# A change to a kernel

A Trainium2 kernel in raw Bass. Each change is traced through the code before it is run; then its result is given, and at the end why.

## The inputs

The reference program's inputs, by name, type and shape:

~~~text
x: float32 [6250, 256]
src: int32 [106250]
dst: int32 [106250]
node_type_24: int32 [6250]
L0_gnn_emb: float32 [24, 256]
L0_gnn_le_W1: float32 [1024, 512]
L0_gnn_le_b1: float32 [1024]
L0_gnn_ln_g: float32 [1024]
L0_gnn_ln_b: float32 [1024]
L0_gnn_le_W2: float32 [256, 1024]
L0_gnn_le_b2: float32 [256]
L0_gnn_W1: float32 [256, 256]
L0_gnn_al1: float32 [4, 64]
L0_gnn_ar1: float32 [4, 64]
L0_gnn_b1: float32 [256]
L0_gnn_W2: float32 [256, 256]
L0_gnn_al2: float32 [4, 64]
L0_gnn_ar2: float32 [4, 64]
L0_gnn_b2: float32 [256]
L0_ffn_W_fx: float32 [256, 512]
L0_ffn_b_fx: float32 [512]
L0_ffn_W_x: float32 [256, 512]
L0_ffn_b_x: float32 [512]
L0_ffn_W_slice: float32 [64, 64]
L0_ffn_b_slice: float32 [64]
L0_ffn_W_q: float32 [64, 64]
L0_ffn_W_k: float32 [64, 64]
L0_ffn_W_v: float32 [64, 64]
L0_ffn_W_out: float32 [512, 256]
L0_ffn_b_out: float32 [256]
L0_ffn_temperature: float32 [1, 8, 1, 1]
~~~

## The kernel

This version passes the check below. Parts that the changes do not touch are left out, as marked.

~~~python
from contextlib import ExitStack
import concourse.bass as bass
from concourse import mybir
ALU = mybir.AluOpType
ACT = mybir.ActivationFunctionType
AX = mybir.AxisListType
F32 = mybir.dt.float32
BF16 = mybir.dt.bfloat16
# ... lines 9 to 14 stand in the diff
CLASSES = 24
FF = 1024
NT = -(-N // P)
TAIL = N - (NT - 1) * P
TPB = 32
BP = TPB * HEADS
ET = 832
EP = ET * P
NB = ET // TPB
PAIRS = NB // 2
DUOS = TPB // 2
DUOS_HELD = 4
EPP = EP // P
ROW = D + 2 * HEADS
NW = NT * P + P
BIG = 1e30
LN_EPS = 1e-5
SLOPE = 0.2
# ... lines 33 to 38 stand in the diff
    def sem(self, name):
        return self.ctx.enter_context(self.nc.semaphore(name))
    def sb(self, name, shape, dt=F32):
        return self.ctx.enter_context(self.nc.sbuf_tensor(name, shape, dt))
def sems(nc, ctx, *names):
# ... lines 44 to 49 stand in the diff
    for j in range(-4, 1):
        step(j, j % 4)
    with eng.Fori(0, (NT - 5) // 4) as k:
# ... lines 53 to 56 left out
def by_four(eng, step):
    with eng.Fori(0, NT // 4) as k:
# ... lines 59 to 63 left out
def constants_and_weights(c):
    nc, d = c.nc, c.d
    with ExitStack() as ctx:
        def sb(name, shape, dt=F32):
            return ctx.enter_context(nc.sbuf_tensor(name, shape, dt))
# ... lines 69 to 71 left out
        table = sb("table", [96, FF])
# ... lines 73 to 95 left out
        (dst_in, src_in, seq_in, table_in, fold_in, late_in, attn_in, emb_in, pool_done, v_step, p_step, a_step,
         zeroed, equal) = sems(
# ... lines 98 to 102 left out
        PE = ["base", "lasts", "rel0", "rel4", "src0", "src4", "table", "attn1", "attn2",
              "fused0", "fused1", "fused2", "fused3", "fused4", "fused5", "fused6", "fused7", "bias1"]
# ... lines 105 to 107 left out
        def edges_of(t, n, eng, done):
            eng.dma_start(t[:, 0:WHOLE, :], d[n][0:WHOLE * P, :].rearrange("(g p) e -> p g e", p=P)).then_inc(done, 16)
            eng.dma_start(t[0:LEFT, WHOLE, :], d[n][WHOLE * P:ET, :]).then_inc(done, 16)
        with nc.Block(no_gpsimd_drain=True) as block:
            @block.sync
            def _(sp):
# ... lines 114 to 138 left out
            def _(act):
                edges_of(src_i, "src", act, src_in)
                act.wait_ge(pool_done, 2)
                with nc.allow_non_contiguous_dma(reason="short vectors"):
                    for i in range(2):
                        for j, a in enumerate(("al", "ar")):
                            for u in range(2):
                                to = attn[i][u * HID:(u + 1) * HID].rearrange("p k a -> p (k a)")
                                at = HEADS * j + u
# ... lines 148 to 150 left out
                    act.dma_start(seq[:], bass.AP(dst_at.tensor, dst_at.offset, [[EPP, P], [1, EPP + 1]])).then_inc(seq_in, 16)
# ... lines 152 to 154 left out
                A(c.base_bc[:, 512:ET], pm[3][:, 0:ET - 512], ACT.Copy).then_inc(a_step, 1)
                act.wait_ge(p_step, pe_at["lasts"])
                A(ends[:, 1:513], pm[4][0:HEADS, :], ACT.Copy)
                A(ends[:, 513:ET + 1], pm[5][0:HEADS, 0:ET - 512], ACT.Copy).then_inc(a_step, 1)
                act.wait_ge(p_step, pe_at["rel0"])
                A(c.rel[:, 0:512], pm[7][:], ACT.Copy).then_inc(a_step, 1)
                act.wait_ge(p_step, pe_at["rel4"])
                A(c.rel[:, 512:ET], pm[1][:, 0:ET - 512], ACT.Copy).then_inc(a_step, 1)
                for k in range(8):
                    act.wait_ge(p_step, pe_at[f"fused{k}"])
                    A(c.fused[:, k, :], pm[4 + k % 2][:, 0:ROW], ACT.Copy).then_inc(a_step, 1)
                act.wait_ge(p_step, pe_at["bias1"])
                A(c.bias1[:], pm[6][:, 0:ROW], ACT.Copy).then_inc(a_step, 1)
            @block.gpsimd
            def _(pool):
# ... lines 170 to 193 left out
            def _(dve):
# ... lines 195 to 246 left out
                for to, e in ((same[:, 0, :], 0), (c.single[:], 1)):
                    V.tensor_tensor(to, c.base_bc[0:HEADS, :], ends[:, e:e + ET], ALU.is_equal).then_inc(equal, 1)
# ... lines 249 to 270 left out
            def _(pe):
                M, T = nc.tensor.matmul, nc.tensor.transpose
# ... lines 273 to 275 left out
                for t, at, m in ((firsts, 2, P), (lasts, 4, HEADS)):
                    pe.wait_ge(v_step, v_at["firsts" if at == 2 else "lasts"])
# ... lines 278 to 281 left out
                for t, banks, after in ((rel_f, (7, 1), "rel"), (src_f, (6, 0), "src")):
                    pe.wait_ge(v_step, v_at[after])
                    for half in range(2):
                        for g in range(4 * half, min(7, 4 * half + 4)):
                            rows = min(P, ET - g * P)
# ... lines 287 to 317 left out
def encode(c):
    nc, d = c.nc, c.d
    with ExitStack() as ctx:
        def sb(name, shape, dt=F32):
            return ctx.enter_context(nc.sbuf_tensor(name, shape, dt))
# ... lines 323 to 329 left out
        fe = [sb(f"fe{i}", [P, ROW]) for i in range(2)]
# ... lines 331 to 334 left out
        rows = [sb(f"rows{i}", [P, P], I32) for i in range(2)]
# ... lines 336 to 342 left out
        in_ = sems(nc, ctx, "x_in0", "x_in1")
        stored = sems(nc, ctx, "fe_stored0", "fe_stored1")
        scattered = sems(nc, ctx, "er_scattered0", "er_scattered1")
        found = sems(nc, ctx, "rows_in0", "rows_in1")
        (chain, xn_ready, hot_ready, z_half, xT_done, xT_ready, z_done, var_x, std_x, var_z, std_z, scale_z, zn_ready,
         zT_done, yT_ready, fe_done, fe_ready, tile_ready, start_ready) = sems(
# ... lines 349 to 351 left out
        free_x, counted, zeroed = sems(nc, ctx, "free_x", "counted", "zeroed2")
        with nc.Block(no_gpsimd_drain=True) as block:
            @block.sync
            def _(sp):
                def store(j, q):
                    sp.wait_ge(fe_ready, j + 1)
                    sp.dma_start(d["table1"][bass.ds(j * P, P), :], fe[q][:]).then_inc(stored[q], 16)
                def load(j, q, n=P):
                    sp.wait_ge(free_x, j + 1)
                    sp.dma_start(x[q][0:n, :], d["x"][bass.ds(j * P, n), :]).then_inc(in_[q], 16)
                    at = d["labels"]
                    sp.dma_start(lab[q][:], at[bass.ds(j * P, P)].unsqueeze(0).broadcast_to([96, P])).then_inc(in_[q], 16)
# ... lines 364 to 368 left out
                for o in range(0, flat, 2048):
                    w = min(2048, flat - o)
                    sp.dma_start(v[:, o:o + w], c.acc[:, 0, 0:w]).then_inc(zeroed, 16)
# ... lines 372 to 385 left out
            def _(pool):
                def fetch(j, q):
                    pool.wait_ge(tile_ready, j + 1)
                    pool.nop(nofuse=True)
                    nc.gpsimd.indirect_dma_start(
                        out=rows[q][:], out_offset=None, in_=d["dst"],
                        in_offset=bass.IndirectOffsetOnAxis(ap=tile_i[q][:], axis=0)).then_inc(found[q], 16)
                def scatter(j, q, n=P):
                    pool.wait_ge(fe_ready, j + 1)
                    pool.wait_ge(start_ready, j + 1)
                    pool.nop(nofuse=True)
                    nc.gpsimd.indirect_dma_start(
                        out=d["er_start1"], out_offset=bass.IndirectOffsetOnAxis(ap=start_i[q][0:n, :], axis=0),
                        in_=fe[q][0:n, D + HEADS:ROW], in_offset=None).then_inc(scattered[q], 16)
# ... lines 400 to 410 left out
                for q in range(2):
                    pool.wait_ge(scattered[q], 16 * len(range(q, NT, 2)))
            @block.vector
            def _(dve):
                V = nc.vector
                def stats_x(j, q):
                    dve.wait_ge(in_[q], 16 * (2 * (j // 2) + 2) if isinstance(j, int) else (j + 2 - q) * 16)
# ... lines 418 to 454 left out
                def edge_start(j, q):
                    if not known_below(j, 2):
                        dve.wait_ge(scattered[q], (j - q) * 8)
                    dve.wait_ge(found[q], 16 * (j // 2 + 1) if isinstance(j, int) else (j + 2 - q) * 8)
# ... lines 459 to 466 left out
                def features(j, q):
                    if not known_below(j, 2):
                        dve.wait_ge(stored[q], (j - q) * 8)
                        dve.wait_ge(scattered[q], (j - q) * 8)
                    dve.wait_ge(fe_done, j + 1)
                    V.tensor_tensor(fe[q][:], p_fe[:, 0:ROW], c.bias1[:], ALU.add).then_inc(fe_ready, 1)
# ... lines 473 to 493 left out
            def _(act):
# ... lines 495 to 499 left out
                def copy_x(j, q):
                    act.wait_ge(xT_done, j + 1)
                    A(xnT[q][:], p_xT[:, 0:D], ACT.Copy).then_inc(xT_ready, 1)
# ... lines 503 to 534 left out
            def _(pe):
                M, T = nc.tensor.matmul, nc.tensor.transpose
# ... lines 537 to 557 left out
                def fe_mm(j, q):
                    pe.wait_ge(yT_ready, 2 * j + 2)
                    if not known_below(j, 1):
                        pe.wait_ge(fe_ready, j)
# ... lines 562 to 576 left out
                with pe.Fori(1, (NT - 3) // 2) as k:
                    tile(2 * k + 1, 1)
                    tile(2 * k + 2, 0)
                tile(NT - 2, 1, ahead=1)
                tile(NT - 1, 0, ahead=0)
# ... lines 582 to 595 stand in the diff
        def sb(name, shape, dt=F32):
            return ctx.enter_context(nc.sbuf_tensor(f"{name}_{layer}", shape, dt))
        def two(name, shape, dt=F32):
            return [sb(f"{name}{i}", shape, dt) for i in range(2)]
        rows = two("rows", [P, TPB, ROW])
        scaled = sb("scaled", [P, DUOS_HELD, 2, D])
        window = sb("window", [P, DUOS_HELD, 2, P])
        idx_now = two("idx_now", [P, TPB], I32)
        er = two("er_now", [BP, P])
        el = sb("el", [P, BP])
        dst_i = two("dst_i", [BP, P + 2], I32)
# ... lines 607 to 618 left out
        carried = sb("carried", [HEADS, NB * TPB + 1])
        sums = sb("sums", [HEADS, NB * TPB + 1])
# ... lines 621 to 626 left out
        fade_t = sb("fade_t", [BP, TPB])
        fades = two("fades", [P, 2, TPB])
        room = rows[1][:].rearrange("p t r -> p (t r)")
# ... lines 630 to 635 stand in the diff
        p_w = [ctx.enter_context(nc.psum_tensor(f"p_w{i}_{layer}", [P, 512], F32)) for i in range(2)]
        turned_e, e, run_max, node_max = (p_e[0:BP, i * P:(i + 1) * P] for i in range(4))
        run_sum, full_sum, prob, node_sum = turned_e, e, run_max, node_max
        p_fade = p_carry[:, 320:320 + 2 * TPB]
        wt = [p[:, 0:BP] for p in p_w]
        iota = [p[:, 256:256 + P] for p in p_w]
        (idx_ready, prep_by_dve, prep_by_pe, prep_by_act, scaled_ready, mm_done, copied, fixed, cleared) = sems(
            nc, ctx, *(f"{n}_{layer}" for n in ("idx_ready", "prep_by_dve", "prep_by_pe", "prep_by_act", "scaled_ready",
# ... lines 644 to 658 stand in the diff
            wxT = scaled[0:SD].rearrange("p a u n -> p (a u n)").rearrange("p (h n) -> p h n", h=SH)
            bx_w = window[0:SD].rearrange("p a u n -> p (a u) n")
            wsl = weight[0:SD, 0:SG]
# ... lines 662 to 665 left out
            slices_in, slice_v, slice_p = sems(nc, ctx, "slices_in", "slice_v", "slice_p")
# ... lines 667 to 671 left out
        PE_PREP = ["eT", "last", "bring", "ends", "bring_sum", "turn", "fades"]
# ... lines 673 to 676 left out
            return b * len(PE_PREP) + PE_PREP.index(name) + 1
        def by_act(b, name):
            return b * len(ACT_PREP) + ACT_PREP.index(name) + 1
# ... lines 680 to 685 stand in the diff
                def load(b, q):
                    if not known_below(b, 2):
                        sp.wait_ge(prep_by_dve, by_dve(b - 2, "e0"))
                    ee = d[f"er_edge{layer}"]
                    sp.dma_start(er[q][:], ee.rearrange("h (b t e) -> b t h e", t=TPB, e=P)[bass.ds(b, 1)].rearrange(
                        "b t h e -> (b t) h e")).then_inc(loaded[q], 16)
                    sp.dma_start(dst_i[q][:], d["dst_over"][bass.ds(b * TPB, TPB), :].unsqueeze(1).broadcast_to(
                        [TPB, HEADS, P + 2])).then_inc(loaded[q], 16)
                sp.dma_start(er_at, d[f"er_start{layer}"].rearrange("(p a) h -> p a h", p=P)).then_inc(moved, 16)
                if layer == 1:
# ... lines 696 to 704 left out
                                     (c.b_out[:], bcast_rows(d["b_out"], P, D))):
                            sp.dma_start(t, n).then_inc(slices_in, 16)
                for h in range(HEADS):
# ... lines 708 to 718 stand in the diff
                        sp.dma_start(d["table2"][j * P:(j + 1) * P, :], fe[j % HELD_FE][:]).then_inc(stored[j % HELD_FE], 16)
                    for r in range(HELD_FE):
                        sp.wait_ge(stored[r], 16 * len(range(r, NT, HELD_FE)))
            @block.gpsimd
            def _(pool):
                nc.gpsimd.indirect_dma_start(
                    out=first_row[:], out_offset=None, in_=d[f"table{layer}"],
                    in_offset=bass.IndirectOffsetOnAxis(ap=c.first_id[:], axis=0)).then_inc(row_in, 16)
                with pool.Fori(0, PAIRS) as k:
                    for q in range(2):
                        b = 2 * k + q
                        pool.wait_ge(idx_ready, b + 1)
# ... lines 731 to 736 stand in the diff
                                in_offset=bass.IndirectOffsetOnAxis(ap=idx_now[q][:, s:s + 1], axis=0)
                            ).then_inc(gathered[q], 16)
                if layer == 1:
# ... lines 740 to 761 stand in the diff
                    def after(name):
                        dve.wait_ge(slice_v, SLICE_V.index(name) + 1)
                    def turned(name):
# ... lines 765 to 789 left out
                def index(b, q):
                    V.tensor_copy(idx_now[q][:], c.idx[:, bass.ds(b * TPB, TPB)]).then_inc(idx_ready, 1)
                def prep(b, q):
# ... lines 793 to 818 left out
                    def last():
# ... lines 820 to 822 left out
                    def carries():
                        dve.wait_ge(prep_by_pe, by_pe(b, "last"))
# ... lines 825 to 831 left out
                    def own():
# ... lines 833 to 853 left out
                    def pass_sums():
                        dve.wait_ge(prep_by_pe, by_pe(b, "ends"))
                        V.tensor_tensor(passed[:], p_carry[0:HEADS, 128 + TPB:128 + 2 * TPB],
                                        c.single[:, bass.ds(b * TPB, TPB)], ALU.mult).then_inc(prep_by_dve, 1)
                    def carry_sums():
                        after("passed")
                        V.tensor_tensor_scan(sums[:, bass.ds(b * TPB + 1, TPB)], passed[:], p_carry[0:HEADS, 128:128 + TPB],
                                             sums[:, bass.ds(b * TPB, 1)], ALU.mult, ALU.add).then_inc(prep_by_dve, 1)
                    def bring_sums():
                        after("sums")
                        V.tensor_tensor(in_sum[:], p_carry[0:HEADS, 128 + TPB:128 + 2 * TPB],
                                        sums[:, bass.ds(b * TPB, TPB)], ALU.mult).then_inc(prep_by_dve, 1)
# ... lines 866 to 885 left out
                    return {0: [same_], 1: [cut_], 13: [add, leak], 14: [forth, back], 15: [last], 17: [carries, bring],
                            18: [own, full], 19: [shift], 21: [sum_forth], 22: [sum_back, ends_],
                            24: [pass_sums, carry_sums, bring_sums], 26: [own_sum, sum_full, guard],
                            27: [invert, weigh, fade]}
                def make_window(k, q, p, by):
                    dve.wait_ge(mm_done, 2 * k + 2)
                    V.tensor_tensor(window[:, slot(q, p)], iota[by].unsqueeze(1).broadcast_to([P, 2, P]),
                                    c.rel[:, bass.ds(2 * k, 2)].unsqueeze(2).broadcast_to([P, 2, P]), ALU.is_equal)
                def scale(q, p):
                    V.tensor_tensor(scaled[:, slot(q, p)].rearrange("p u (h f) -> p u h f", h=HEADS),
                                    rows[q][:, 2 * p:2 * p + 2, 0:D].rearrange("p u (h f) -> p u h f", h=HEADS),
                                    wt[q][:, 2 * HEADS * p:2 * HEADS * (p + 1)].rearrange("p (u h) -> p u h", h=HEADS).unsqueeze(
                                        3).broadcast_to([P, 2, HEADS, HID]), ALU.mult).then_inc(scaled_ready, 1)
# ... lines 899 to 904 stand in the diff
                                                   in1=p_part[s % RING][:, a * P:a * P + 1], op0=ALU.mult, op1=ALU.add)
                    o.then_inc(fixed, 1)
                def bases(i, n):
                    return nc.values_load_multi_w_load_instructions(
                        c.base[0:1, bass.ds(i, n)], engines=DVE_ONLY, min_val=0, max_val=N,
                        skip_runtime_bounds_check_because="a node's number")[1]
# ... lines 911 to 917 stand in the diff
                        old = 2 * k - 2
                        if p == 0:
                            if not known_below(b, 1):
                                at = bases(old, 2)
                        elif p % 4 == 1:
                            at = bases(old, 8 if p + 4 <= DUOS else 2 * (DUOS - p))
                        to = (q, p + 1) if p + 1 < DUOS else (1 - q, 0)
                        of = (q, 2 * p - 2) if p > 0 else (1 - q, TPB - 2)
                        scales = ahead or p + 1 < DUOS
                        fixes = p > 0 or not known_below(b, 1)
                        u = 2 * ((p - 1) % 4) if p > 0 else 0
                        if scales:
                            make_window(k + 1, *to, q)
                        if fixes:
                            fix(old, *of, at[u])
                        for step in steps.get(2 * p, ()):
                            step()
                        if scales:
                            if p + 1 == DUOS:
                                dve.wait_ge(prep_by_act, by_act(b + 1, "fades"))
                            scale(*to)
                        if fixes:
# ... lines 940 to 954 stand in the diff
                dve.wait_ge(moved, 16)
                dve.wait_ge(row_in, 16)
                for h in range(HEADS):
# ... lines 958 to 960 left out
                if layer == 1:
                    V.memset(c.acc[:], 0.0).then_inc(cleared, 1)
# ... lines 963 to 968 left out
                dve.wait_ge(cleared, 5 if layer == 1 else 4)
                dve.sem_inc(fixed, RING)
# ... lines 971 to 982 left out
                with dve.Fori(1, PAIRS - 1) as k:
                    batch(2 * k, 0, True, more=True)
                    batch(2 * k + 1, 1, True, more=True)
                batch(NB - 2, 0, True)
                batch(NB - 1, 1, False)
            @block.scalar
            def _(act):
                A = nc.scalar.activation
                def rectify(m):
                    act.wait_ge(bias_in, 16 * 2)
                    act.wait_ge(fixed, min(ET, complete_after(4 * m + 3)) + RING)
                    o, w = NODE_CHUNKS[m]
# ... lines 995 to 1003 stand in the diff
                        act.wait_ge(prep_by_dve, by_dve(b, "down"))
                        A(alpha[:], full_max[:, 0:1], ACT.Exp, bias=carry[:], scale=-1.0)
                        A(prob, down[:], ACT.Exp).then_inc(prep_by_act, 1)
                    def copy_fades():
# ... lines 1008 to 1016 stand in the diff
                            at = nc.values_load_multi_w_load_instructions(
                                c.base[0:1, bass.ds(i, 8)], engines=ACT_ONLY, min_val=0, max_val=N,
                                skip_runtime_bounds_check_because="a node's number")[1]
                        act.wait_ge(mm_done, i + HELD + 1)
                        act.wait_ge(copied, i + RING)
                        A(c.acc[:, :, bass.ds(at[s % 8] + 1, P - 1)],
                          p_part[s % RING][:, 0:2 * P].rearrange("p (a n) -> p a n", a=2)[:, :, 1:P],
# ... lines 1024 to 1043 stand in the diff
                M, T = nc.tensor.matmul, nc.tensor.transpose
                def slice_weights():
                    pe.wait_ge(slices_in, 16 * 6)
                    for k in range(2):
                        for h in range(SH):
                            m = M(p_part[k][:, h * SG:(h + 1) * SG], wxT[:, h, k * P:(k + 1) * P], wsl, start=True, stop=True)
                        m.then_inc(slice_p, 1)
                    pe.wait_ge(slice_v, SLICE_V.index("ones") + 1)
                    for h in range(SH):
                        m = M(p_part[2][:, h * SG:(h + 1) * SG], bx_w[:, h, :], wsl, start=True, stop=True)
                    m.then_inc(slice_p, 1)
                    pe.wait_ge(slice_v, SLICE_V.index("wc1") + 1)
# ... lines 1056 to 1061 stand in the diff
                        pe.wait_ge(prep_by_act, by_act(NB - 1, "fades"))
                    else:
                        pe.wait_ge(fe_ready, j - 2)
                    for k in range(2):
                        m = M(p_fe[j % 3][:, 0:ROW], c.acc[:, k, j * P:(j + 1) * P], c.gext2[:, k, :], start=k == 0,
                              stop=k == 1)
                    m.then_inc(fe_done, 1)
                def prep(b, q):
                    def eT():
                        pe.wait_ge(prep_by_act, by_act(b, "el"))
                        pe.nop(nofuse=True)
                        T(turned_e, el[:], c.ident[:]).then_inc(prep_by_pe, 1)
                    def last():
                        pe.wait_ge(prep_by_dve, by_dve(b, "last_max"))
                        pe.nop(nofuse=True)
                        M(p_carry[0:HEADS, 0:TPB], c.is_head[:], last_max[:], start=True,
                          stop=True).then_inc(prep_by_pe, 1)
                    def bring():
                        pe.wait_ge(prep_by_dve, by_dve(b, "brought"))
                        pe.nop(nofuse=True)
                        M(p_carry[0:BP, 64:64 + TPB], c.head_parts[:], brought[:], start=True,
                          stop=True).then_inc(prep_by_pe, 1)
                    def ends_():
                        pe.wait_ge(prep_by_dve, by_dve(b, "ends"))
                        pe.nop(nofuse=True)
                        M(p_carry[0:HEADS, 128:128 + 2 * TPB], c.is_head[:], ends[:].rearrange("p a t -> p (a t)"),
                          start=True, stop=True).then_inc(prep_by_pe, 1)
                    def bring_sum():
                        pe.wait_ge(prep_by_dve, by_dve(b, "in_sum"))
                        pe.nop(nofuse=True)
                        M(p_carry[0:BP, 256:256 + TPB], c.head_parts[:], in_sum[:], start=True,
                          stop=True).then_inc(prep_by_pe, 1)
                    def turn():
                        pe.wait_ge(prep_by_dve, by_dve(b, "weight"))
                        pe.nop(nofuse=True)
                        T(wt[q], weight[:], c.ident[:]).then_inc(prep_by_pe, 1)
                    def fades_():
                        pe.wait_ge(prep_by_dve, by_dve(b, "fade"))
                        pe.nop(nofuse=True)
                        for a in range(2):
                            m = M(p_fade[:, a * TPB:(a + 1) * TPB], c.to_rows[:, a, :], fade_t[:], start=True, stop=True)
                        m.then_inc(prep_by_pe, 1)
                    return {13: eT, 15: last, 17: bring, 22: ends_, 24: bring_sum, 27: turn, 28: fades_}
                def batch(b, q, ahead):
                    steps = prep(b + 1, 1 - q) if ahead else {}
                    for s in range(TPB):
                        i = b * TPB + s
                        if s % 2 == 0:
                            pe.wait_ge(scaled_ready, b * DUOS + s // 2 + 1 + 2 * DUOS)
# ... lines 1111 to 1124 stand in the diff
                if layer == 2:
                    slice_weights()
                for _, step in sorted(prep(0, 0).items()):
                    step()
                with pe.Fori(0, PAIRS - 1) as k:
                    batch(2 * k, 0, True)
                    batch(2 * k + 1, 1, True)
# ... lines 1132 to 1138 stand in the diff
XM = 2 * GROUP
def slice_sums(c, swT, std, tables, p_sum, bank):
    nc, d = c.nc, c.d
    with ExitStack() as ctx:
        def sb(name, shape):
            return ctx.enter_context(nc.sbuf_tensor(name, shape, F32))
# ... lines 1145 to 1160 left out
        x_in = sems(nc, ctx, *(f"jx_in{i}" for i in range(4)))
        x2_out = sems(nc, ctx, *(f"x2_out{i}" for i in range(XM)))
        (h_ready, h_turned, x2_ready, stat, var_ready, std_ready, rstd_ready, x2_turned, x2T_ready, l_done, logit_ready,
         top_ready, low_ready, ex_ready, total_ready, inv_ready, scale_ready, sw_ready, sum_done, sw_turned, swT_ready) = sems(
# ... lines 1165 to 1177 left out
        with nc.Block(no_gpsimd_drain=True) as block:
            @block.sync
            def _(sp):
                def load(j):
                    n = TAIL if j == NT - 1 else P
                    if j >= 4:
                        sp.wait_ge(x2_ready, j - 3)
                    sp.dma_start(x[j % 4][0:n, :], d["x"][j * P:j * P + n, :]).then_inc(x_in[j % 4], 16)
# ... lines 1186 to 1200 left out
            def _(dve):
# ... lines 1202 to 1248 left out
            def _(pool):
# ... lines 1250 to 1268 left out
            def _(act):
                A = nc.scalar.activation
                def rectify(b):
# ... lines 1272 to 1274 left out
                    i.then_inc(h_ready, 1)
# ... lines 1276 to 1281 left out
                def copy_x(j):
# ... lines 1283 to 1286 left out
                    A(x2T[q][:].rearrange("p k n -> p (k n)"), p_xT[:, 0:D], ACT.Copy).then_inc(x2T_ready, 1)
                def keep(j):
                    act.wait_ge(sw_turned, j + 1)
                    A(swT[:, :, j * P:(j + 1) * P], p_t[:].rearrange("p (k n) -> p k n", k=4),
                      ACT.Copy).then_inc(swT_ready, 1)
# ... lines 1292 to 1308 left out
            def _(pe):
                M, T = nc.tensor.matmul, nc.tensor.transpose
                def turn_h(j):
                    pe.wait_ge(h_ready, j // 4 + 1)
# ... lines 1313 to 1353 left out
class SliceTables:
    def __init__(self, nc, ctx, acc):
# ... lines 1356 to 1360 left out
        (self.in_room,) = sems(nc, ctx, "slice_tables_in")
    def load(self, sp, d):
        for k in range(2):
            sp.dma_start(self.wfx[:, k, :], d["W_fx"][k * P:(k + 1) * P, :]).then_inc(self.in_room, 16)
        sp.dma_start(self.bfx, d["b_fx"].unsqueeze(0)).then_inc(self.in_room, 16)
        for t, n in ((self.wq, "W_q"), (self.wk, "W_k"), (self.wv, "W_v")):
            sp.dma_start(t, d[n]).then_inc(self.in_room, 16)
        sp.dma_start(self.wo, d["W_out"].rearrange("(s p) n -> p s n", p=P)).then_inc(self.in_room, 16)
def slice_block(c):
    nc, d = c.nc, c.d
    with ExitStack() as ctx:
# ... lines 1372 to 1374 left out
        bank = [ctx.enter_context(nc.psum_tensor(f"bank{i}", [P, 512], F32)) for i in range(4)]
# ... lines 1376 to 1378 left out
def attention_and_output(c, swT, std, tables, p_sum, bank):
    nc, d = c.nc, c.d
    with ExitStack() as ctx:
        def sb(name, shape, dt=F32):
            return ctx.enter_context(nc.sbuf_tensor(name, shape, dt))
# ... lines 1384 to 1403 left out
        v_step, p_step, a_step, cleared, xb_ready, y_done, y_ready = sems(
            nc, ctx, "a_v", "a_p", "a_a", "a_cleared", "xb_ready", "y_done", "y_ready")
        loaded = sems(nc, ctx, *(f"x2_in{i}" for i in range(4)))
        stored = sems(nc, ctx, "y_stored0", "y_stored1")
# ... lines 1408 to 1411 left out
        PE = ["qkT", "qk", "share", "meanT", "tokT_a", "tokT_b", "uT_a", "uT_b", "lg_a", "lg_b", "v", "exT_a", "exT_b",
              "oT_a", "oT_b", "vp0", "vp1", "vp2", "vp3"]
# ... lines 1414 to 1421 left out
        at = [slice(h * SG, (h + 1) * SG) for h in range(SH)]
# ... lines 1423 to 1431 left out
        with nc.Block(no_gpsimd_drain=True) as block:
            @block.gpsimd
            def _(pool):
# ... lines 1435 to 1442 left out
            def _(dve):
# ... lines 1444 to 1501 left out
            def _(act):
# ... lines 1503 to 1538 left out
            def _(pe):
                M, T = nc.tensor.matmul, nc.tensor.transpose
# ... lines 1541 to 1626 left out
            def _(sp):
                def load(j):
                    if j >= 4:
                        sp.wait_ge(xb_ready, j - 3)
                    sp.dma_start(x2[j % 4][:], d["x2"][j * P:(j + 1) * P, :]).then_inc(loaded[j % 4], 16)
# ... lines 1632 to 1653 left out
        c.acc = c.sb("acc", [P, 2, NW])
# ... lines 1655 to 1670 left out
            c.gext2 = c.sb("gext2", [P, 2, ROW])
# ... lines 1672 to 1691 left out
def kernel(**inputs):
# ... lines 1693 to 1696 left out
    src, dst = np.asarray(inputs["src"]), np.asarray(inputs["dst"])
# ... lines 1698 to 1714 left out
    dram = {n[3:]: nc.dram_tensor(n, a.shape, mybir.dt.from_np(a.dtype), kind="ExternalInput").ap()
            for n, a in arrays.items()}
    for i in (1, 2):
        dram[f"table{i}"] = nc.dram_tensor(f"table{i}", [NT * P, ROW], F32, kind="Internal").ap()
        dram[f"er_start{i}"] = nc.dram_tensor(f"er_start{i}", [EP, HEADS], F32, kind="Internal").ap()
        dram[f"er_edge{i}"] = nc.dram_tensor(f"er_edge{i}", [HEADS, EP], F32, kind="Internal").ap()
    dram["weight_sums"] = nc.dram_tensor("weight_sums", [HEADS, NT * P], F32, kind="Internal").ap()
    dram["x2"] = nc.dram_tensor("x2_rows", [NT * P, D], F32, kind="Internal").ap()
    dram["out"] = nc.dram_tensor("out_0", [N, D], F32, kind="ExternalOutput").ap()
    build(nc, dram)
    return run_bass_kernel_spmd(nc, [arrays], core_ids=[0]).results[0]["out_0"]
~~~

## The check

Each version is built for the chip and then run in the instruction-level simulator with its race detector on. The run must end, and the outputs must be finite and agree with the reference within bounds. A version can fail by a data race, a semaphore race, a deadlock, NaN or inf, wrong values, a read of memory that it has not written, or a refusal by the build. The simulator fills memory that was never written with NaN and refuses most reads of bytes that still belong to an earlier tile.

## Change 1, to the kernel above

~~~diff
--- before.py
+++ after.py
@@ -9,6 +9,7 @@
 I32 = mybir.dt.int32
 DVE_ONLY = (mybir.EngineType.DVE,)
 ACT_ONLY = (mybir.EngineType.Activation,)
+SP_ONLY = (mybir.EngineType.SP,)
 P = 128
 N, E, D = 6250, 106250, 256
 HEADS, HID = 4, 64
@@ -33,6 +34,8 @@
 RING = 4
 SH, SD, SG = 8, 64, 64
 INNER = SH * SD
+OWN_BY_SP = 96
+OWN_BY_ACT = P - OWN_BY_SP
 class Core:
     def __init__(self, nc, ctx, dram):
         self.nc, self.ctx, self.d = nc, ctx, dram
@@ -44,6 +47,8 @@
     return [ctx.enter_context(nc.semaphore(n)) for n in names]
 def known_below(j, n):
     return isinstance(j, int) and j < n
+def known(j, n):
+    return isinstance(j, int) and j == n
 def a_tile(j):
     return not isinstance(j, int) or 0 <= j < NT
 def staggered(eng, step):
@@ -582,14 +587,16 @@
 NODE_CHUNKS = [(o, min(512, NT * P - o)) for o in range(0, NT * P, 512)]
 def complete_after(j):
     return -(-(E - N + P * (j + 1)) // P)
+LAST_TWO = ET - 2 * TPB
 RECTIFIED_AT = {}
 for _m in range(len(NODE_CHUNKS)):
-    _s = max(0, complete_after(4 * _m + 3) + 3 - (ET - TPB))
-    RECTIFIED_AT.setdefault(min(_s, TPB), []).append(_m)
-FEATURES_AT = {t: [] for t in range(TPB + 1)}
+    RECTIFIED_AT.setdefault(min(max(0, complete_after(4 * _m + 3) + 3 - LAST_TWO), 2 * TPB), []).append(_m)
+ER_AT = {t: [] for t in range(2 * TPB + 1)}
+FEATURES_AT = {t: [] for t in range(2 * TPB + 1)}
 for _j in range(NT):
-    _s = max(max(0, complete_after(4 * (_j // 4) + 3) + 4 - (ET - TPB)), 1 + 5 * _j // 7)
-    FEATURES_AT[min(_s, TPB)].append(_j)
+    _s = complete_after(4 * (_j // 4) + 3) + 4 + _j % 4 // 2 - LAST_TWO
+    ER_AT[min(_s, 2 * TPB)].append(_j)
+    FEATURES_AT[min(max(_s, TPB + 1 + 5 * _j // 7), 2 * TPB)].append(_j)
 def edges(c, layer):
     nc, d = c.nc, c.d
     with ExitStack() as ctx:
@@ -630,6 +637,9 @@
         er_at = room[:, 0:EPP * HEADS].rearrange("p (a h) -> p a h", h=HEADS)
         spread = room[:, EPP * HEADS:2 * EPP * HEADS].rearrange("p (h a) -> p h a", h=HEADS)
         first_row = sb("first_row", [P, ROW])
+        own_rows = sb("own_rows", [P, ROW])
+        own_src = sb("own_src", [1, P], I32)
+        act_src = sb("act_src", [1, PAIRS * OWN_BY_ACT], I32)
         p_part = [ctx.enter_context(nc.psum_tensor(f"p_part{i}_{layer}", [P, 512], F32)) for i in range(RING)]
         p_e = ctx.enter_context(nc.psum_tensor(f"p_e_{layer}", [P, 512], F32))
         p_carry = ctx.enter_context(nc.psum_tensor(f"p_carry_{layer}", [P, 512], F32))
@@ -644,15 +654,23 @@
                                                 "mm_done", "copied", "fixed", "cleared")))
         moved, row_in, scanned = sems(nc, ctx, *(f"{n}_{layer}" for n in ("er_moved", "row_in", "scanned")))
         gathered = sems(nc, ctx, *(f"gathered{i}_{layer}" for i in range(2)))
+        own_named, act_named, own_in, own_placed = sems(
+            nc, ctx, *(f"{n}_{layer}" for n in ("own_named", "act_named", "own_in", "own_placed")))
         loaded = sems(nc, ctx, *(f"batch_in{i}_{layer}" for i in range(2)))
         HELD_FE = 6
         if layer == 1:
             fe = [sb(f"fe_next{i}", [P, ROW]) for i in range(HELD_FE)]
             start_i = sb("start_next", [P, NT], I32)
             p_fe = [p_e, p_carry, p_w[0]]
+            er_next = sb("er_next", [P, NT, 2 * HEADS])
+            def p_er(bank, u):
+                return p_part[bank][:, 2 * P + 2 * HEADS * u:2 * P + 2 * HEADS * (u + 1)]
+            er_done, er_ready = sems(nc, ctx, "er2_done", "er2_ready")
+            def step_of(b, s):
+                return (b - NB + 2) * TPB + s if isinstance(b, int) and b >= NB - 2 else None
             h_ready, start_ready, fe_done, fe_ready = sems(nc, ctx, "h_ready", "start2_ready", "fe2_done", "fe2_ready")
             stored = sems(nc, ctx, *(f"fe2_stored{i}" for i in range(HELD_FE)))
-            scattered = sems(nc, ctx, *(f"er2_scattered{i}" for i in range(HELD_FE)))
+            (scattered,) = sems(nc, ctx, "er2_scattered")
         if layer == 1:
             (bias_in,) = sems(nc, ctx, "bias_in")
         else:
@@ -680,6 +698,7 @@
         def slot(q, p):
             return (q * DUOS + p) % DUOS_HELD
         HELD = 2 * DUOS_HELD
+        BY_POOL = (TPB, TPB - 1)
         with nc.Block(no_gpsimd_drain=True) as block:
             @block.sync
             def _(sp):
@@ -708,11 +727,37 @@
                     sp.wait_ge(scanned, h + 1)
                     sp.dma_start(d[f"er_edge{layer}"][h].rearrange("(p a) -> p a", p=P), spread[:, h, :]).then_inc(moved, 16)
                 sp.wait_ge(moved, 16 * (1 + HEADS))
+                def name_own(k):
+                    sp.dma_start(own_src[:], d["src"][bass.ds(2 * TPB * k + TPB, 1), :]).then_inc(own_named, 16)
+                def load_own(k, last=False):
+                    sp.wait_ge(own_named, 16 * k + 16)
+                    if not known_below(k, 1):
+                        sp.wait_ge(own_placed, k)
+                    sp.nop(nofuse=True)
+                    for o in range(0, OWN_BY_SP, 8):
+                        at = nc.values_load_multi_w_load_instructions(
+                            own_src[0:1, o:o + 8], engines=SP_ONLY, min_val=0, max_val=N - 1,
+                            skip_runtime_bounds_check_because="a node's number")[1]
+                        for r in range(8):
+                            sp.dma_start(own_rows[o + r:o + r + 1, :],
+                                         d[f"table{layer}"][bass.ds(at[r], 1), :]).then_inc(own_in, 16)
+                    if not last:
+                        name_own(k + 1)
+                name_own(0)
+                named = d["src"]
+                sp.dma_start(act_src[:].rearrange("o (k r) -> o k r", r=OWN_BY_ACT),
+                             bass.AP(named.tensor, named.offset + TPB * P + OWN_BY_SP,
+                                     [[0, 1], [2 * TPB * P, PAIRS], [1, OWN_BY_ACT]])).then_inc(act_named, 16)
                 load(0, 0)
                 load(1, 1)
-                with sp.Fori(1, PAIRS) as k:
+                load_own(0)
+                with sp.Fori(1, PAIRS - 1) as k:
                     load(2 * k, 0)
                     load(2 * k + 1, 1)
+                    load_own(k)
+                load(NB - 2, 0)
+                load(NB - 1, 1)
+                load_own(PAIRS - 1, last=True)
                 if layer == 1:
                     for j in range(NT):
                         sp.wait_ge(fe_ready, j + 1)
@@ -731,6 +776,8 @@
                         for s in range(TPB):
                             if s % 4 == 0:
                                 pool.wait_ge(scaled_ready, b * DUOS + s // 2 + 2)
+                            if s < TPB - BY_POOL[q]:
+                                continue
                             pool.nop(nofuse=True)
                             nc.gpsimd.indirect_dma_start(
                                 out=rows[q][:, s, :], out_offset=None, in_=d[f"table{layer}"],
@@ -740,22 +787,23 @@
                     pool.wait_ge(start_ready, 1)
                     for j in range(NT):
                         n = TAIL if j == NT - 1 else P
-                        pool.wait_ge(fe_ready, j + 1)
+                        pool.wait_ge(er_ready, j + 1)
                         pool.nop(nofuse=True)
                         nc.gpsimd.indirect_dma_start(
                             out=d["er_start2"], out_offset=bass.IndirectOffsetOnAxis(ap=start_i[0:n, j:j + 1], axis=0),
-                            in_=fe[j % HELD_FE][0:n, D + HEADS:ROW], in_offset=None).then_inc(scattered[j % HELD_FE], 16)
-                    for r in range(HELD_FE):
-                        pool.wait_ge(scattered[r], 16 * len(range(r, NT, HELD_FE)))
+                            in_=er_next[0:n, j, HEADS:2 * HEADS], in_offset=None).then_inc(scattered, 16)
+                    pool.wait_ge(scattered, 16 * NT)
             @block.vector
             def _(dve):
                 V = nc.vector
                 def features(j):
                     if j >= HELD_FE:
                         dve.wait_ge(stored[j % HELD_FE], 16 * (j // HELD_FE))
-                        dve.wait_ge(scattered[j % HELD_FE], 16 * (j // HELD_FE))
                     dve.wait_ge(fe_done, j + 1)
                     V.tensor_copy(fe[j % HELD_FE][:], p_fe[j % 3][:, 0:ROW]).then_inc(fe_ready, 1)
+                def right_terms(js, bank):
+                    for u, j in enumerate(js):
+                        V.tensor_copy(er_next[:, j, :], p_er(bank, u)).then_inc(er_ready, 1)
                 def slice_weights():
                     def step(ins):
                         ins.then_inc(slice_v, 1)
@@ -899,6 +947,8 @@
                 def fix(i, q, s, at):
                     dve.wait_ge(copied, i + RING + 1)
                     dve.wait_ge(fixed, i + RING)
+                    if layer == 1 and isinstance(i, int) and i >= LAST_TWO:
+                        right_terms(ER_AT[i - LAST_TWO], s % RING)
                     for a in range(2):
                         col = c.acc[:, a, bass.ds(at, 1)]
                         o = V.scalar_tensor_tensor(out=col, in0=col, scalar=fades[q][:, a, s:s + 1],
@@ -911,7 +961,7 @@
                 def batch(b, q, ahead, more=False):
                     steps = prep(b + 1, 1 - q) if ahead else {}
                     if more:
-                        dve.wait_ge(gathered[q], (b + 2 - q) * 8 * TPB)
+                        dve.wait_ge(gathered[q], (b + 2 - q) * 8 * BY_POOL[q])
                         index(b + 2, q)
                     for p in range(DUOS):
                         k = b * DUOS + p
@@ -940,15 +990,19 @@
                             fix(old + 1, of[0], of[1] + 1, at[u + 1])
                         for step in steps.get(2 * p + 1, ()):
                             step()
-                        if layer == 1 and not ahead:
-                            for j in FEATURES_AT.get(2 * p - 2, []) + FEATURES_AT.get(2 * p - 1, []):
+                        t = step_of(b, 2 * p - 2) if layer == 1 else None
+                        if t is not None:
+                            for j in FEATURES_AT.get(t, []) + FEATURES_AT.get(t + 1, []):
                                 features(j)
                     if not ahead:
                         at = bases(ET - 2, 2)
                         fix(ET - 2, q, TPB - 2, at[0])
                         fix(ET - 1, q, TPB - 1, at[1])
                         if layer == 1:
-                            for t in range(TPB - 2, TPB + 1):
+                            for t in range(2 * TPB - 2, 2 * TPB + 1):
+                                if t == 2 * TPB:
+                                    dve.wait_ge(er_done, 1)
+                                    right_terms(ER_AT[t], 0)
                                 for j in FEATURES_AT[t]:
                                     features(j)
                 index(0, 0)
@@ -995,9 +1049,15 @@
                     for a in range(2):
                         i = A(c.acc[:, a, o:o + w], c.acc[:, a, o:o + w], ACT.Relu, bias=c.gat_b[:, 0, a:a + 1])
                     i.then_inc(h_ready, 1)
-                def prep(b, q):
+                def prep(b, q, k):
+                    def place():
+                        act.wait_ge(own_in, 16 * P * k + 16 * P)
+                        act.wait_ge(scaled_ready, b * DUOS + 1)
+                        A(rows[1][:, 0, :], own_rows[:], ACT.Copy).then_inc(own_placed, 1)
                     def pick():
-                        act.wait_ge(gathered[q], (b + 2 - q) * 8 * TPB)
+                        act.wait_ge(gathered[q], (b + 2 - q) * 8 * BY_POOL[q])
+                        if q == 1:
+                            act.wait_ge(own_placed, k + 1)
                         A(el[:].rearrange("p (t h) -> p t h", h=HEADS), rows[q][:, :, D:D + HEADS],
                           ACT.Copy).then_inc(prep_by_act, 1)
                     def probs():
@@ -1008,9 +1068,22 @@
                         act.wait_ge(prep_by_pe, by_pe(b, "fades"))
                         A(fades[q][:].rearrange("p a t -> p (a t)"), p_fade,
                           ACT.Copy).then_inc(prep_by_act, 1)
-                    return {12: pick, 19: probs, 29: copy_fades}
-                def batch(b, q, ahead):
-                    steps = prep(b + 1, 1 - q) if ahead else {}
+                    steps = {12: pick, 19: probs, 29: copy_fades}
+                    if q == 1:
+                        steps[11] = place
+                    return steps
+                def own_numbers(k, o):
+                    return nc.values_load_multi_w_load_instructions(
+                        act_src[0:1, bass.ds(OWN_BY_ACT * k + o, 8)], engines=ACT_ONLY, min_val=0, max_val=N - 1,
+                        skip_runtime_bounds_check_because="a node's number")[1]
+                def load_own(r, node):
+                    act.dma_start(own_rows[OWN_BY_SP + r:OWN_BY_SP + r + 1, :],
+                                  d[f"table{layer}"][bass.ds(node, 1), :]).then_inc(own_in, 16)
+                OWN_AT = ([s for s in range(13, 29, 2)], [s for s in range(TPB) if s % 4 != 3])
+                def batch(k, q, ahead):
+                    b = 2 * k + q
+                    steps = prep(b + 1, 1 - q, k + q) if ahead else {}
+                    own = {} if known_below(k, PAIRS) else {s: i + 8 * q for i, s in enumerate(OWN_AT[q])}
                     for s in range(TPB):
                         i = b * TPB + s
                         if s % 8 == 0:
@@ -1024,20 +1097,33 @@
                           ACT.Copy).then_inc(copied, 1)
                         if s in steps:
                             steps[s]()
-                        if layer == 1 and not ahead:
-                            for m in RECTIFIED_AT.get(s, ()):
+                        if s in own:
+                            r = own[s]
+                            if r == 0:
+                                act.wait_ge(own_placed, k + 1)
+                            if r % 8 == 0:
+                                nodes = own_numbers(k + 1, r)
+                            load_own(r, nodes[r % 8])
+                        if layer == 1 and step_of(b, s) is not None:
+                            for m in RECTIFIED_AT.get(step_of(b, s), ()):
                                 rectify(m)
                 act.sem_inc(copied, RING)
+                act.wait_ge(act_named, 16)
+                act.nop(nofuse=True)
+                for r in range(OWN_BY_ACT):
+                    if r % 8 == 0:
+                        nodes = own_numbers(0, r)
+                    load_own(r, nodes[r % 8])
                 act.wait_ge(cleared, 5 if layer == 1 else 4)
-                for _, step in sorted(prep(0, 0).items()):
+                for _, step in sorted(prep(0, 0, 0).items()):
                     step()
                 with act.Fori(0, PAIRS - 1) as k:
-                    batch(2 * k, 0, True)
-                    batch(2 * k + 1, 1, True)
-                batch(NB - 2, 0, True)
-                batch(NB - 1, 1, False)
+                    batch(k, 0, True)
+                    batch(k, 1, True)
+                batch(PAIRS - 1, 0, True)
+                batch(PAIRS - 1, 1, False)
                 if layer == 1:
-                    for m in RECTIFIED_AT[TPB]:
+                    for m in RECTIFIED_AT.get(2 * TPB, ()):
                         rectify(m)
             @block.tensor
             def _(pe):
@@ -1056,6 +1142,14 @@
                     for k in range(2):
                         m = M(p_part[3][:], ones[:], c.wc[:, k, :], start=k == 0, stop=k == 1)
                     m.then_inc(slice_p, 1)
+                def right_terms(js, bank):
+                    m = None
+                    for u, j in enumerate(js):
+                        pe.wait_ge(h_ready, j // 4 + 1)
+                        for k in range(2):
+                            m = M(p_er(bank, u), c.acc[:, k, j * P:(j + 1) * P], c.gext2[:, k, D:ROW], start=k == 0,
+                                  stop=k == 1)
+                    return m
                 def features(j):
                     pe.wait_ge(h_ready, j // 4 + 1)
                     if j < 3:
@@ -1111,14 +1205,16 @@
                         pe.wait_ge(copied, i + 1)
                         pe.wait_ge(fixed, i + 1)
                         at = slot(q, s // 2)
+                        if layer == 1 and step_of(b, s) is not None:
+                            right_terms(ER_AT[step_of(b, s)], s % RING)
                         for a in range(2):
                             m = M(p_part[s % RING][:, a * P:(a + 1) * P], scaled[:, at, s % 2, a * P:(a + 1) * P],
                                   window[:, at, s % 2, :], start=True, stop=True)
                         m.then_inc(mm_done, 1)
                         if s in steps:
                             steps[s]()
-                        if layer == 1 and not ahead:
-                            for j in FEATURES_AT.get(s, ()):
+                        if layer == 1 and step_of(b, s) is not None:
+                            for j in FEATURES_AT.get(step_of(b, s), ()):
                                 features(j)
                 pe.sem_inc(mm_done, HELD)
                 pe.sem_inc(scaled_ready, 2 * DUOS)
@@ -1132,7 +1228,9 @@
                 batch(NB - 2, 0, True)
                 batch(NB - 1, 1, False)
                 if layer == 1:
-                    for j in FEATURES_AT[TPB]:
+                    pe.wait_ge(fixed, ET + RING)
+                    right_terms(ER_AT[2 * TPB], 0).then_inc(er_done, 1)
+                    for j in FEATURES_AT[2 * TPB]:
                         features(j)
 GROUP = 7
 LEAD = 10
~~~

### Trace

1. Hunks in order.
- SP_ONLY, OWN_BY_SP=96, OWN_BY_ACT=32 and `known` are added.
- LAST_TWO=832-64=768. RECTIFIED_AT and FEATURES_AT are re-indexed over two batches; ER_AT is new.
- SBUF: own_rows, own_src, act_src, er_next. PSUM: `p_er`, columns 256 and up of p_part.
- Semaphores: own_named, act_named, own_in, own_placed, er_done, er_ready, and one `scattered` instead of six.
- SP loads 96 rows per pair and ACT 32. Pool skips s=0 of odd batches. `gathered[1]` counts 31 per batch.
- DVE and PE gain `right_terms`. ACT gains `place` and `own_numbers`. Pool's scatter reads er_next.

2. Does the split cover 128 rows? SP handles o=0..88 step 8, rows 0..95. ACT: OWN_AT[0] is 13,15..27, eight entries (r=0..7); OWN_AT[1] has 24 entries (r=8..31). `r % 8 == 0` refills at r=0 (s=13), r=8 (q=1, s=0), 16 and 24, so `nodes` is always bound before use. 96+32=128.

3. Are the numbers the right ones? The skipped tile of batch 2k+1 is 64k+32; `name_own(k)` reads src row `2 * TPB * k + TPB`, the same. act_src starts at 32*128+96 with a stride of 64*128. Its last element is 4096+96+12*8192+31=102527, below 106496. The last tile is 800, before the padded end (106250/128=830.1). How c.idx is built is left out; src_f is transposed on PE into such a table.

4. Can `own_in` be met by the wrong round? Place k waits 2048(k+1). SP round k+1 starts behind `sp.wait_ge(own_placed, k)` with its own k, and ACT's behind `act.wait_ge(own_placed, k + 1)` at r=0. Thus no increment of a later round comes before the earlier place, and each wait needs all 128 full increments. The maximum is 13*2048=26624.

5. Is own_src overwritten while it is read? `name_own(k + 1)` follows twelve register loads whose values feed DMAs already issued by SP, so those loads are over. The next read waits `own_named` 16k+16, all increments so far. act_src is written once, and ACT reads it behind act_named>=16.

6. rows[1][:, 0, :] as the target of place. For k=0, `scaled_ready >= 17` is met by PE's `sem_inc(scaled_ready, 2 * DUOS)` alone, yet rows[1] is also `room`, which holds er_at and spread. Does the copy hit er_at while DVE's scans read it? own_in>=2048 needs SP's 96 loads, and SP issues them after `sp.wait_ge(moved, 16 * (1 + HEADS))`. That closes it. For k=1 the wait is 3*16+1=49, less 32 is 17 duos: duo 0 of batch 1 is scaled, so the old row is used. The old el read, ACT's own earlier step 12, is covered as well: DVE scaled that duo only after waiting `by_act(b + 1, "fades")`.

7. Who reads the placed row? `pick` waits own_placed>=k+1. DVE's scale of (1,0) waits `by_act(b + 1, "fades")`, raised after place and pick. Pool gathers only s>=1 there. Batch 1: (1+2-1)*8*31=496=31*16; batch 3: 992. Even batches: 512 each. idx_now is still read by Pool only, so index() is guarded.

8. Deadlock at start: ACT now waits act_named, whose DMA needs moved, which needs DVE's scans. DVE's printed start waits moved, row_in and then cleared; no printed wait there names ACT's later work. Copied's +4 is raised first. In steady state SP load(2k+1) needs e0 of batch 2k-1, prepared in batch 2k-2, before place k in batch 2k. Final: SP round 12 needs own_placed 12, raised in batch 22. No cycle.

9. Timetable. complete_after(j)=783+j here. Rectify m is at 786+4m+3-768=21+4m: 21, 25, ..., 61 (m=10), with m=11,12 at 64. ER_AT: 22+4m holds two tiles and 23+4m two more, up to 63 (j=42,43); ER_AT[64]=[44..48]. Both are in j order, so the er_ready and h_ready counts match.

10. Is chunk m final when rectified in batch 24? The wait is fixed>=786+4m+4, tiles through 785+4m. Every later node has at least its own edge by the same formula, so tiles from 786+4m have base >= 512(m+1). ACT's own copies of the earlier tiles are covered by the same wait, since DVE's `fix` of each tile waits `copied, i + RING + 1` first.

11. Could ACT's wait at s=21 block? Tile 785 is fixed by DVE at p=9 after steps up to 18. Those need PE step 17, and neither needs ACT 22. At s=25, tile 789 is fixed at p=11, after step 21, which needs probs at 19: done. At s=29, copy_fades runs first and needs PE 28; rectify(2) needs tile 793, fixed at p=13. PE tile 30 waits h_ready 3, raised after s=29. No loop.

12. p_er bank. PE writes it after `copied, i + 1` and `fixed, i + 1`, so tile i-4 has left bank s%4. Each u finishes k=0,1 before the next `start`, so the bank-wide bit clear breaks no open group; data in columns 256..271 survive the main matmuls. DVE reads after `copied, i + RING + 1`, hence after mm_done for tile i, with PE completing in order and ACT's read over. PE reuses the bank only after fixed i+5, raised behind these copies. Reader and writer never meet, as the Trainium skill's PSUM page demands per bank and quadrant.

13. Tail: t=64. PE waits `fixed, ET + RING`, writes p_part[0] columns 256..295 and raises er_done; DVE waits er_done after the features of 62 and 63. PE has issued features 63 before that wait. ACT supplies h_ready 12 and 13 through `RECTIFIED_AT.get(2 * TPB, ())`. It drains.

14. Features stay at t>=33, batch 25, so p_e, p_carry and p_w[0] are borrowed no earlier. DVE handles t=2p-2 and 2p-1: p=0 of batch 25 gives 30,31, empty; the end loop takes 62..64. The removed scattered wait guarded fe reads by Pool; Pool now reads er_next, whose slots are written once each, behind er_ready>=j+1. Columns 4..7 of `D:ROW` equal `D + HEADS:ROW`.

15. Where c.gext2 is loaded is left out; PE reads it one batch earlier than before. New SBUF is 1056+512+1664+1568=4800 bytes per partition; the total cannot be formed. PSUM tensors stay at eight banks.

16. Weighing: no printed line yields a fault. The riskiest access is place into rows[1][:, 0, :] at k=0, over er_at, closed by `sp.wait_ge(moved, 16 * (1 + HEADS))` ahead of the loads that own_in counts. The remaining risk lies in left-out lines and register use. The forecast is a pass.

Verdict before the run: it passes the check (chance of passing: 84 in 100).

### Result

The version passed the check. It also gave the right result on a Trainium2 chip.

## Why change 1 passed

A near version failed with a data race:

~~~text
PsumBankConflict: PSUM bank conflict (core 0): DVE READ(p_carry_1) and the earlier PE WRITE(p_carry_1) both use PSUM bank 5, partitions 0-31, and nothing orders them: the earlier instruction is PE instruction #3022 and engine DVE is only synchronized with PE instructions through #3012.
Prior Instruction I-11690 :  PE Matmult out=[dt.float32@p_carry_1_set+408:[[512, 128], [1, 8]]] in=[dt.float32@gext2_set+520:[[528, 128], [1, 8]], dt.float32@acc_set+6784:[[12800, 128], [1, 128]]] start_tensor_calc=False stop_tensor_calc=True tile_size=(128, 128) tile_position=(0, 0)  update:S[er2_done]++1
[cut]
~~~

From that version to this one (the hunks that bear on the fault; 3 others are left out):

~~~diff
--- before.py
+++ after.py
@@ -665,5 +664,6 @@
             p_fe = [p_e, p_carry, p_w[0]]
             er_next = sb("er_next", [P, NT, 2 * HEADS])
-            p_er = [p_carry[:, 384 + 2 * HEADS * i:384 + 2 * HEADS * (i + 1)] for i in range(ER_SLOTS)]
+            def p_er(bank, u):
+                return p_part[bank][:, 2 * P + 2 * HEADS * u:2 * P + 2 * HEADS * (u + 1)]
             er_done, er_ready = sems(nc, ctx, "er2_done", "er2_ready")
             def step_of(b, s):
@@ -802,7 +802,7 @@
                     dve.wait_ge(fe_done, j + 1)
                     V.tensor_copy(fe[j % HELD_FE][:], p_fe[j % 3][:, 0:ROW]).then_inc(fe_ready, 1)
-                def right_terms(j):
-                    dve.wait_ge(er_done, j + 1)
-                    V.tensor_copy(er_next[:, j, :], p_er[j % ER_SLOTS]).then_inc(er_ready, 1)
+                def right_terms(js, bank):
+                    for u, j in enumerate(js):
+                        V.tensor_copy(er_next[:, j, :], p_er(bank, u)).then_inc(er_ready, 1)
                 def slice_weights():
                     def step(ins):
@@ -948,4 +948,6 @@
                     dve.wait_ge(copied, i + RING + 1)
                     dve.wait_ge(fixed, i + RING)
+                    if layer == 1 and isinstance(i, int) and i >= LAST_TWO:
+                        right_terms(ER_AT[i - LAST_TWO], s % RING)
                     for a in range(2):
                         col = c.acc[:, a, bass.ds(at, 1)]
@@ -991,6 +993,4 @@
                         t = step_of(b, 2 * p - 2) if layer == 1 else None
                         if t is not None:
-                            for j in ER_AT.get(t, []) + ER_AT.get(t + 1, []):
-                                right_terms(j)
                             for j in FEATURES_AT.get(t, []) + FEATURES_AT.get(t + 1, []):
                                 features(j)
@@ -1143,12 +1143,12 @@
                         m = M(p_part[3][:], ones[:], c.wc[:, k, :], start=k == 0, stop=k == 1)
                     m.then_inc(slice_p, 1)
-                def right_terms(j):
-                    pe.wait_ge(h_ready, j // 4 + 1)
-                    if j >= ER_SLOTS:
-                        pe.wait_ge(er_ready, j - ER_SLOTS + 1)
-                    for k in range(2):
-                        m = M(p_er[j % ER_SLOTS], c.acc[:, k, j * P:(j + 1) * P], c.gext2[:, k, D:ROW], start=k == 0,
-                              stop=k == 1)
-                    m.then_inc(er_done, 1)
+                def right_terms(js, bank):
+                    m = None
+                    for u, j in enumerate(js):
+                        pe.wait_ge(h_ready, j // 4 + 1)
+                        for k in range(2):
+                            m = M(p_er(bank, u), c.acc[:, k, j * P:(j + 1) * P], c.gext2[:, k, D:ROW], start=k == 0,
+                                  stop=k == 1)
+                    return m
                 def features(j):
                     pe.wait_ge(h_ready, j // 4 + 1)
@@ -1206,4 +1206,6 @@
                         pe.wait_ge(fixed, i + 1)
                         at = slot(q, s // 2)
+                        if layer == 1 and step_of(b, s) is not None:
+                            right_terms(ER_AT[step_of(b, s)], s % RING)
                         for a in range(2):
                             m = M(p_part[s % RING][:, a * P:(a + 1) * P], scaled[:, at, s % 2, a * P:(a + 1) * P],
@@ -1213,6 +1215,4 @@
                             steps[s]()
                         if layer == 1 and step_of(b, s) is not None:
-                            for j in ER_AT.get(step_of(b, s), ()):
-                                right_terms(j)
                             for j in FEATURES_AT.get(step_of(b, s), ()):
                                 features(j)
~~~

The easiest break is `right_terms`, which puts small matmul results in PSUM while other engines use the same banks. Here `p_er(bank, u)` lies in `p_part[bank]`, a ring bank that is already handed over tile by tile. In the tile loop PE writes it only after `pe.wait_ge(copied, i + 1)` and `pe.wait_ge(fixed, i + 1)`. DVE reads it inside `fix`, behind `dve.wait_ge(copied, i + RING + 1)`, and before the `fixed` increment that lets PE take the bank again. The last group, `ER_AT[2 * TPB]`, is written to bank 0 of the ring after `pe.wait_ge(fixed, ET + RING)`, and DVE reads it outside `fix`, behind `dve.wait_ge(er_done, 1)`.

The near version put `p_er` in `p_carry`, at column `384 + 2 * HEADS * i`, and PE guarded only the slot. Disjoint columns do not help: the message reports bank 5, partitions 0-31, and the Trainium skill's PSUM page names bank and quadrant as the unit. The named Matmult writes column 408, slot 3, from `acc` at 6784 = 6400 + 384, so tile j=3, k=1, issued after edge tile 23 of the batch.

Counting matmuls back from #3022 gives four for j=2,3, two for tile 23 and four for j=0,1, so #3012 would be `ends_`. The DVE read is therefore likely one of the step-24 reads such as `pass_sums`, which waits on `by_pe(b, "ends")` alone; the message does not name it. Those reads still stand here, but no `right_terms` matmul now writes `p_carry`.

The trace in hindsight. The forecast was right. Step 12 decided it: it traced `copied, i + 1`, `fixed, i + 1` and `copied, i + RING + 1` around the ring bank and reached the rule by bank and quadrant. Step 16 named `place` over `er_at` as the riskiest access instead; its closing line holds, but the near failure lay at the place of step 12. The recounts agree: 783+j, 21+4m, 22+4m, 496, 26624, 102527, 4800 bytes. Steps 3 and 15 left `c.idx`, the load of `c.gext2` and the space total to left-out lines; the build, the simulator pass and the right result on the chip settle them for this run.

To carry over. When new matmul output is placed in spare columns of a PSUM bank, list every other engine's reads and writes of that bank and quadrant in the same stretch and find the wait that orders each against the new write. A guard on the slot's own columns is not enough.
